# Windowed rotary attention and gated feed-forward, each with residual and normalisation

A Trainium2 kernel in raw Bass, and a series of changes to it. Each change is traced through the code, then its result is given.

The input is taken in eight blocks of 512 tokens, and `phase_a` runs attention for one block in 16 steps, four head groups times four query tiles, while the next block's projection and rotary stage are prepared. PE issues matmuls and transposes, ACT copies PSUM and takes exponentials, DVE does rotary products, score merging and normalisation, Pool computes low parts and inverse deviations, and SP issues the DMAs. Operands are split into a rounded high part and a low remainder, so that three products stand in for one full-precision product. Later phases run the gated feed-forward network from attention results kept in DRAM. Order between engines comes from counting semaphores whose wait values are mostly computed from block, step and tile numbers, over buffers many of which alternate between two slots.

## The inputs

The reference program's inputs, by name, type and shape:

~~~text
L0_attn_x: float32 [8, 512, 256]
L0_attn_Wqkv: float32 [256, 768]
L0_attn_Wout: float32 [256, 256]
L0_ffn_w1_w: float32 [1024, 256]
L0_ffn_w1_s: float32 [1024]
L0_ffn_w2_w: float32 [1024, 256]
L0_ffn_w2_s: float32 [1024]
L0_ffn_h1_w: float32 [1024, 1024]
L0_ffn_h1_s: float32 [1024]
L0_ffn_h2_w: float32 [1024, 1024]
L0_ffn_h2_s: float32 [1024]
L0_ffn_w3_w: float32 [256, 1024]
L0_ffn_w3_s: float32 [256]
~~~

## The kernel

This version passes the check below. Parts that the changes do not touch are left out, as marked.

~~~python
from contextlib import ExitStack
import numpy as np
import concourse.bass as bass
from concourse import mybir
ALU = mybir.AluOpType
ACT = mybir.ActivationFunctionType
AX = mybir.AxisListType
F32 = mybir.dt.float32
F32R = mybir.dt.float32r
U8 = mybir.dt.uint8
P = 128
NB = 8
TB = 512
NT = TB // P
D = 256
KD = D // P
H = 16
HD = D // H
HALF = HD // 2
HID = 1024
KH = HID // P
WINDOW = 128
EPS = 1e-5
GH = 4
NG = H // GH
STEPS = NG * NT
SLOT = 64
PARTS = 3 * HD
NST = 4
MASKED = 3e38
GLU_COLS = 2 * KD * P
HID_COLS = KH * P
W3_COLS = D
PACK = GLU_COLS + 2 * HID_COLS + W3_COLS
NPIECE = 4
PIECE = PACK // NPIECE
QKV_STEP = {1: 0, 3: 1, 7: 2, 10: 3}
STACK_STEP = {s: [s - 3] for s in range(3, 14)} | {14: [11, 12], 15: [13]}
LATE_STACK = {0: [14], 1: [15]}
SHARED_STEPS = (3, 4, 5, 7, 8, 9, 11, 12, 13, 15)
LAST_SHARED_STEPS = (3, 4, 5, 8, 9, 12, 13)
def shared_uses(b, s, first, flush):
    if first:
        return {7: 0, 11: 1, 15: 2}[s]
    before_block = len(SHARED_STEPS) * b - 7
    if flush:
        return before_block + LAST_SHARED_STEPS.index(s)
    return before_block + SHARED_STEPS.index(s)
def wait_count(eng, sem, count):
    if not isinstance(count, int) or count > 0:
        eng.wait_ge(sem, count)
def over_blocks(eng, block):
    block(0, 0, True, False)
    with eng.Fori(0, (NB - 2) // 2) as pair:
        for j in (1, 2):
            block(pair * 2 + j, j % 2, False, False)
    block(NB - 1, (NB - 1) % 2, False, True)
def build(nc, x, xT, wqkv, wout, wffn, s1, s2, sh1, sh2, s3, cos, sin, lower, upper, bias, ident, out):
    x_v = x.rearrange("(b t p) d -> b p t d", b=NB, t=NT)
    out_v = out.rearrange("(b t p) d -> b p t d", b=NB, t=NT)
    with ExitStack() as ctx:
        def scratch(name, shape, dt=F32):
            return nc.dram_tensor(name, shape, dt, kind="Internal").ap()
        w_hi_d = scratch("w_hi_d", (NB, P, PACK))
# ... lines 65 to 70 left out
        def sb(name, shape, dt=F32):
            size = int(np.prod(shape[1:])) * (1 if dt == U8 else 4)
            at = cursor[0]
            cursor[0] += (size + 31) // 32 * 32
            return nc.alloc_sbuf_tensor_at(name, shape, dt, offset=at)
        def bank(name):
            return ctx.enter_context(nc.psum_tensor(name, [P, 512], F32))
        def sem(name):
            return ctx.enter_context(nc.semaphore(name))
# ... lines 80 to 156 left out
        ps_score = [banks[3], banks[4]]
        ps_probT, ps_head, ps_shared = banks[5], banks[6], banks[7]
        ps_stack_r = ps_stack[:, :].bitcast(F32R)
        ps_gate, ps_up, ps_h = [banks[0], banks[1]], [banks[2], banks[3]], [banks[4], banks[5]]
        ps_oT = [banks[2], banks[3]]
        ps_y = [banks[6], banks[7]]
        N_CONST = 12
        const_in = sem("const_in")
        wattn_in = sem("wattn_in")
        const_set = sem("const_set")
        wattn_hi = sem("wattn_hi")
        wattn_split = sem("wattn_split")
        xT_in, xT_hi_ready, xT_ready = sem("xT_in"), sem("xT_hi_ready"), sem("xT_ready")
# ... lines 170 to 201 left out
        @block.sync
        def _(sp):
            sp.dma_start(xT_s[:], xT[0]).then_inc(xT_in, 16)
            sp.dma_start(wq_f[:], wqkv).then_inc(wattn_in, 16)
            sp.dma_start(wo_f[:], wout).then_inc(wattn_in, 16)
            for dst, src in ((ident_s, ident), (cos_s, cos), (sin_s, sin[0]), (nsin_s, sin[1]), (lower_s, lower),
                             (upper_s, upper), (bias_s, bias), (s1_s, s1), (s2_s, s2),
                             (sh1_s, sh1), (sh2_s, sh2), (s3_s, s3)):
                sp.dma_start(dst[:], src).then_inc(const_in, 16)
            def results(b, flush):
                sp.wait_ge(x1_ready, 2 * b + 2)
                sp.dma_start(x1_d[b], res[:]).then_inc(x1_out, 16)
                sp.wait_ge(shared_read, shared_uses(b + 1, 13, False, flush) + 1)
                sp.dma_start(x1T_d[b], x1T_s[:]).then_inc(x1T_out, 16)
            def phase_a(b, par, first, last):
                if not last:
                    sp.wait_ge(xT_ready, b + 1)
                    sp.dma_start(xT_s[:], xT[b + 1]).then_inc(xT_in, 16)
                wait_count(sp, x_in, 16 * b)
                sp.dma_start(x_s[par][:], x_v[b]).then_inc(x_in, 16)
                for q in range(NPIECE):
                    wait_count(sp, piece_lo_ready, NPIECE * b + q)
                    sp.dma_start(piece[:], wffn[b, :, q * PIECE:(q + 1) * PIECE]).then_inc(piece_in, 16)
                    sp.wait_ge(piece_lo_ready, NPIECE * b + q + 1)
                    sp.dma_start(w_hi_d[b, :, q * PIECE:(q + 1) * PIECE], piece_hi[:].bitcast(F32)).then_inc(piece_out, 16)
                    sp.dma_start(w_lo_d[b, :, q * PIECE:(q + 1) * PIECE], piece_lo[:].bitcast(F32)).then_inc(piece_out, 16)
                if not first:
                    results(b - 1, False)
# ... lines 230 to 247 left out
            def phase_b(b, load_next):
                if load_next:
                    sp.wait_ge(bx_ready, b + 1)
                    sp.dma_start(bx_s[:], x1T_d[b + 1]).then_inc(bx_in, 16)
                for m in range(KH):
                    sp.wait_ge(h1_ready, KH * b + m + 1)
                    sp.dma_start(h1_d[b, :, m, :], h1_s[m % 2][:]).then_inc(h1_out[m % 2], 16)
# ... lines 255 to 266 left out
            def load_h1(b, k):
                wait_count(sp, h1_split, KH * b + k - 3)
                sp.dma_start(h1_in[k % 4][:], h1_d[b, :, k, :]).then_inc(h1_in_s[k % 4], 16)
            def results_c(b):
                sp.wait_ge(y_ready, 2 * (b + 1))
                sp.dma_start(out_v[b], y_s[:]).then_inc(y_out, 16)
            for k in range(KH):
                load_h1(0, k)
            def phase_c(b, par, first, last):
                for k in range(KH):
                    if not last:
                        load_h1(b + 1, k)
                    if k == 5:
                        if not first:
                            results_c(b - 1)
                        wait_count(sp, y_sum, 2 * b)
                        sp.dma_start(x1_s[:], x1_d[b]).then_inc(x1_in, 16)
# ... lines 284 to 287 left out
        def _(pe):
            def qkv(b, t):
                if t == 0:
                    pe.wait_ge(xT_ready, b + 1)
                wait_count(pe, qk_read, NT * b + t)
                wait_count(pe, v_read, NT * b + t)
                for kc in range(KD):
                    xh = xT_hi[:, kc, t * P:(t + 1) * P]
                    xl = xT_lo[:, kc, t * P:(t + 1) * P]
                    for n, (a, w) in enumerate(((xh, wq_hi), (xh, wq_lo), (xl, wq_hi))):
                        first, last = kc == 0 and n == 0, kc == KD - 1 and n == 2
                        pe.matmul(ps_qk[:, :], a, w[:, kc, 0:2 * D], start=first, stop=last)
                        mm = pe.matmul(ps_v[:, 0:D], a, w[:, kc, 2 * D:3 * D], start=first, stop=last)
                mm.then_inc(qkv_done, 1)
            def stack_transpose(b, g):
                t, part = g // NST, g % NST
                wait_count(pe, stackT_read, STEPS * b + g)
                pe.wait_ge(stack_lo, 2 * (NT * b + t + 1))
                pe.wait_ge(stack_hi2, 2 * (NT * b + t + 1))
                flat = stack[t % 2][:].rearrange("p h s d -> p (h s d)")
                at = (part % 2) * H * SLOT + (part // 2) * 4 * P
                for j in range(4):
                    mm = pe.transpose(ps_stack_r[:, j * P:(j + 1) * P], flat[:, at + j * P:at + (j + 1) * P],
                                      ident_r[:, :])
                mm.then_inc(stackT_done, 1)
            def scores(b, par, s):
                hg, i = s // NT, s % NT
                if hg in (0, 2):
                    if i == 0:
                        pe.wait_ge(stackT_read, NST * NT * b + (NST * NT - 2 if hg == 0 else NST * NT))
                k0 = max(i - 1, 0) * P
                for j in range(2):
                    hp = 2 * hg + j
                    for r in range(2):
                        if j == 0:
                            wait_count(pe, merged, 2 * (STEPS * b + s - 1) + r + 1)
                        lo = SLOT * r
                        mm = pe.matmul(ps_score[r][:, j * 2 * P:(j + 1) * 2 * P],
                                       qT[par][lo:lo + PARTS, hp, i * P:(i + 1) * P],
                                       kT[par][lo:lo + PARTS, hp, k0:k0 + 2 * P], start=True, stop=True)
                        if j == 1:
                            mm.then_inc(score_done, 1)
            def prob_transpose(b, s):
                wait_count(pe, probT_read, STEPS * b + s)
                pe.wait_ge(exp_done, STEPS * b + s + 1)
                for c in range(GH):
                    mm = pe.transpose(ps_probT[:, c * P:(c + 1) * P], prob[s % 2][:, c, :], ident_s[:, :])
                mm.then_inc(probT_done, 1)
            def weigh(b, par, s, j):
                hg = s // NT
                if j == 0:
                    wait_count(pe, head_read, NG * b + hg)
                n = 2 * P if j < NT - 1 else P
                for c in range(GH):
                    mm = pe.matmul(ps_head[32 * c:32 * c + 32, j * P:j * P + n], v_s[par][:, j, hg * GH + c, :],
                                   probT[j % 2][:, c, 0:n], start=(j == 0), stop=(j == NT - 1),
                                   skip_group_check=True)
                mm.then_inc(head_done, 1)
            def weigh_behind(b, par, s):
                i = s % NT
                if i >= 1:
                    pe.wait_ge(probT_read, STEPS * b + s + 1)
                    weigh(b, par, s, i - 1)
                if i == NT - 1:
                    weigh(b, par, s, i)
            def to_tokens(b, hg, no):
                pe.wait_ge(head_read, NG * b + hg + 1)
                wait_count(pe, shared_read, no)
                for t in range(NT):
                    mm = pe.transpose(ps_shared[:, t * P:(t + 1) * P], headT[:, t * P:(t + 1) * P], ident_s[:, :])
                mm.then_inc(shared_done, 1)
            def turn(src, kc, no):
                pe.wait_ge(shared_read, no)
                for t in range(NT):
                    mm = pe.transpose(ps_shared[:, t * P:(t + 1) * P], src[:, t, kc * P:(kc + 1) * P], ident_s[:, :])
                mm.then_inc(shared_done, 1)
# ... lines 364 to 375 left out
            def shared(b, s, first, flush):
                if s not in SHARED_STEPS or (first and s not in (7, 11, 15)) or (flush and s not in LAST_SHARED_STEPS):
                    return
                no = shared_uses(b, s, first, flush)
                if s % 4 == 3:
                    if s == 3:
                        to_tokens(b - 1, NG - 1, no)
                    else:
                        to_tokens(b, s // 4 - 1, no)
                elif s in (4, 5):
                    turn(att, s - 4, no)
                elif s in (8, 9):
                    project(s - 8, no)
                else:
                    pe.wait_ge(x1_ready, 2 * b)
                    turn(res, s - 12, no)
            def phase_a(b, par, first, last):
                for s in range(STEPS):
                    scores(b, par, s)
                    if s in STACK_STEP and not last:
                        for g in STACK_STEP[s]:
                            stack_transpose(b + 1, g)
                    if s in LATE_STACK and not first:
                        for g in LATE_STACK[s]:
                            stack_transpose(b, g)
                    if s in QKV_STEP and not last:
                        qkv(b + 1, QKV_STEP[s])
                    if s >= 3:
                        weigh_behind(b, par, s - 3)
                    elif not first:
                        weigh_behind(b - 1, 1 - par, s - 3 + STEPS)
                    if s >= 2:
                        prob_transpose(b, s - 2)
                    elif not first:
                        prob_transpose(b - 1, s - 2 + STEPS)
                    shared(b, s, first, False)
            pe.wait_ge(wattn_split, 2)
            pe.wait_ge(const_set, 7)
            for t in range(NT):
                qkv(0, t)
                for part in range(NST):
                    stack_transpose(0, NST * t + part)
            over_blocks(pe, phase_a)
            for s in range(14):
# ... lines 420 to 423 left out
                shared(NB, s, False, True)
            pe.wait_ge(shared_read, shared_uses(NB, 13, False, True) + 1)
            def split_products(acc, w_hi, w_lo, a_hi, a_lo, start, stop):
                pe.matmul(acc, w_hi, a_hi, start=start, stop=False)
                pe.matmul(acc, w_hi, a_lo, start=False, stop=False)
                return pe.matmul(acc, w_lo, a_hi, start=False, stop=stop)
            def phase_b(b, first):
                pe.wait_ge(bx_ready, b + 1)
                for m in range(KH):
                    if first:
                        pe.wait_ge(wb_in[m], 32)
                    for u, (acc, done) in enumerate(((ps_gate, gate_done), (ps_up, up_done))):
                        wait_count(pe, (silu_ready, h0_ready)[u], KH * b + m - 1)
                        for kc in range(KD):
                            at = (u * KD + kc) * P
                            mm = split_products(acc[m % 2][:, :], wglu_hi[:, m, at:at + P], wglu_lo[:, m, at:at + P],
                                                bx_hi[:, kc, :], bx_lo[:, kc, :], kc == 0, kc == KD - 1)
                        mm.then_inc(done, 1)
                for m in range(KH):
                    if first:
# ... lines 444 to 457 left out
            def third(b, m):
                pe.wait_ge(h2_split, KH * b + m + 1)
                if m == 0:
                    wait_count(pe, oT_ready, KD * b)
                for kc in range(KD):
                    mm = split_products(ps_oT[kc][:, :], w3_hi[:, m, kc * P:(kc + 1) * P],
                                        w3_lo[:, m, kc * P:(kc + 1) * P], h2_hi[m % 2][:, :], h2_lo[m % 2][:, :],
                                        m == 0, m == KH - 1)
                mm.then_inc(w3_done, 1)
            def to_rows(b):
                pe.wait_ge(oT_ready, KD * (b + 1))
                for pair in range(2):
                    wait_count(pe, y_sum, 2 * b + pair)
                    for u in range(2):
                        t = 2 * pair + u
                        for kc in range(KD):
                            mm = pe.transpose(ps_y[pair][:, u * D + kc * P:u * D + (kc + 1) * P],
                                              oT_s[:, kc, t * P:(t + 1) * P], ident_s[:, :])
                    mm.then_inc(yT_done, 1)
            def phase_c(b, par, first, last):
                for m in range(KH):
# ... lines 479 to 481 left out
                    for k in range(KH):
                        if m == 0:
                            pe.wait_ge(h1_split, KH * b + k + 1)
                        mm = split_products(ps_h[m % 2][:, :], wh2_hi[:, m, k * P:(k + 1) * P],
                                            wh2_lo[:, m, k * P:(k + 1) * P], h1_hi[par][:, k, :],
                                            h1_lo[par][:, k, :], k == 0, k == KH - 1)
                    mm.then_inc(h2_mm, 1)
                    if first and m == 1:
                        pe.wait_ge(w3_in, 16 * 2 * KH)
# ... lines 491 to 500 left out
        def _(act):
            def split_x(b):
                act.wait_ge(xT_in, 16 * (b + 1))
                wait_count(act, qkv_done, NT * b)
                act.activation(xT_hi[:], xT_s[:], ACT.Copy).then_inc(xT_hi_ready, 1)
            def stage_v(b, par, t):
                act.wait_ge(qkv_done, NT * b + t + 1)
                wait_count(act, head_done, STEPS * (b - 1))
                act.activation(v_s[par][:, t, :, 0:HD], ps_v[:, 0:D].rearrange("p (h d) -> p h d", d=HD),
                               ACT.Copy).then_inc(v_read, 1)
            def stage_hi(b, t):
                act.wait_ge(rope_sum, NT * b + t + 1)
                wait_count(act, stackT_done, NST * (NT * b + t - 1))
                st = stack[t % 2]
                src = qk_s[t % 2][:].rearrange("p (h d) -> p h d", d=HD)
                act.activation(st[:, :, 0, :], src, ACT.Copy).then_inc(stack_hi, 1)
                act.activation(st[:, 0:H, 1, :], src[:, 0:H, :], ACT.Copy).then_inc(stack_hi2, 1)
                act.activation(st[:, H:2 * H, 2, :], src[:, H:2 * H, :], ACT.Copy).then_inc(stack_hi2, 1)
            def stack_out(b, par, g):
                t, part = g // NST, g % NST
                dst = (qT, kT)[part % 2][par]
                act.wait_ge(stackT_done, NST * NT * b + g + 1)
                if g == 0:
                    wait_count(act, score_done, 2 * STEPS * (b - 1))
                act.activation(dst[:, 4 * (part // 2):4 * (part // 2) + 4, t * P:(t + 1) * P],
                               ps_stack[:, :].rearrange("p (j n) -> p j n", n=P), ACT.Copy).then_inc(stackT_read, 1)
            def copy_scores(b, s):
                for r in range(2):
                    act.wait_ge(score_done, 2 * (STEPS * b + s) + r + 1)
                    wait_count(act, exp_done, STEPS * b + s - 1)
                    act.activation(merged_s[s % 2][:, r::2, :],
                                   ps_score[r][:, :].rearrange("p (h n) -> p h n", h=2)[:, :, P:2 * P],
                                   ACT.Copy).then_inc(copied, 1)
            def exponentials(b, s):
                act.wait_ge(low_ready, STEPS * b + s + 1)
                wait_count(act, probT_done, STEPS * b + s - 1)
                for c in range(GH):
                    a = act.activation(prob[s % 2][:, c, :], merged_s[s % 2][:, c, :], ACT.Exp,
                                       bias=low[s % 2][:, c:c + 1], scale=-1.0)
                a.then_inc(exp_done, 1)
            def head_out(b, hg, turned):
                act.wait_ge(head_done, STEPS * b + NT * hg + NT)
                wait_count(act, shared_done, turned)
                act.activation(headT[:, :], ps_head[:, :], ACT.Copy).then_inc(head_read, 1)
            def shared(b, s, first, flush):
                if first or s not in (4, 5, 12, 13):
                    return
                act.wait_ge(shared_done, shared_uses(b, s, first, flush) + 1)
                if s in (4, 5):
                    act.activation(attT_hi[:, s - 4, :], ps_shared[:, :], ACT.Copy).then_inc(shared_hi, 1)
                else:
                    if s == 12:
                        act.wait_ge(x1T_out, 16 * b)
                    act.activation(x1T_s[:, s - 12, :], ps_shared[:, :], ACT.Copy).then_inc(shared_read, 1)
            def phase_a(b, par, first, last):
                for s in range(STEPS):
                    if s % NT:
                        copy_scores(b, s)
                    if s == 0 and not last:
                        split_x(b + 1)
                    if s in STACK_STEP and not last:
                        for g in STACK_STEP[s]:
                            stack_out(b + 1, 1 - par, g)
                    if s in LATE_STACK and not first:
                        for g in LATE_STACK[s]:
                            stack_out(b, par, g)
                    if s - 1 in QKV_STEP and not last:
                        stage_v(b + 1, 1 - par, QKV_STEP[s - 1])
                        stage_hi(b + 1, QKV_STEP[s - 1])
                    if s % NT == 2:
                        if s >= 6:
                            head_out(b, s // NT - 1, 0 if first and s == 6 else shared_uses(b, s - 3, first, False) + 1)
                        elif not first:
                            head_out(b - 1, NG - 1, shared_uses(b - 1, 15, False, False) + 1)
                    shared(b, s, first, False)
                    exponentials(b, s)
            split_x(0)
            act.wait_ge(wattn_in, 32)
            act.activation(wq_hi[:], wq_f[:], ACT.Copy).then_inc(wattn_hi, 1)
            act.activation(wo_hi[:], wo_f[:], ACT.Copy).then_inc(wattn_hi, 1)
            for t in range(NT):
                stage_v(0, 0, t)
# ... lines 583 to 590 left out
            def split_bx(b):
                act.wait_ge(bx_in, 16 * (b + 1))
                wait_count(act, up_done, KH * b)
                act.activation(bx_hi[:], bx_s[:], ACT.Copy).then_inc(bx_hi_ready, 1)
            def h0_high(b, m):
                act.wait_ge(h0_ready, KH * b + m + 1)
                wait_count(act, h1_mm, KH * b)
                act.activation(h0_hi[:, m, :], h0_s[m % 2][:], ACT.Copy).then_inc(h0_hi_ready, 1)
# ... lines 599 to 619 left out
            def split_h1(b, par, k):
                act.wait_ge(h1_in_s[k % 4], 16 * (KH // 4 * b + k // 4 + 1))
                wait_count(act, h2_mm, KH * (b - 1))
                act.activation(h1_hi[par][:, k, :], h1_in[k % 4][:], ACT.Copy).then_inc(h1_hi_ready, 1)
            def out_features(b):
                act.wait_ge(w3_done, KH * (b + 1))
                for kc in range(KD):
                    act.activation(oT_s[:, kc, :], ps_oT[kc][:, :], ACT.Copy,
                                   scale=s3_s[:, kc:kc + 1]).then_inc(oT_ready, 1)
            def phase_c(b, par, first, last):
                for m in range(KH):
                    act.wait_ge(h2_mm, KH * b + m + 1)
# ... lines 632 to 635 left out
                    wait_count(act, w3_done, KH * b + m - 1)
                    act.activation(h2_hi[m % 2][:], h2_s[m % 2][:], ACT.Copy).then_inc(h2_hi_ready, 1)
                    if m == 0 and not first:
                        out_features(b - 1)
# ... lines 640 to 646 left out
        def _(dve):
            dve.memset(neg_half[:], -0.5).then_inc(const_set, 1)
            for st in stack:
                dve.memset(st[:, :, 3, :].bitcast(F32), 0.0).then_inc(const_set, 1)
            for v in v_s:
                dve.memset(v[:, :, :, HD:2 * HD], 1.0).then_inc(const_set, 1)
            dve.wait_ge(const_in, 16 * N_CONST)
            dve.tensor_copy(ident_r[:], ident_s[:]).then_inc(const_set, 1)
            dve.tensor_scalar(take_s[:], bias_s[:], 1.0, None, ALU.is_gt).then_inc(const_set, 1)
            dve.wait_ge(const_set, 7)
            def split_x(b):
                dve.wait_ge(xT_hi_ready, b + 1)
                dve.tensor_tensor(xT_lo[:], xT_s[:], xT_hi[:].bitcast(F32), ALU.subtract).then_inc(xT_ready, 1)
            def rope(b, t):
                dve.wait_ge(qkv_done, NT * b + t + 1)
                wait_count(dve, rope_sum, NT * b + t)
                x4 = ps_qk[:, :].rearrange("p (q h d) -> p q h d", q=2, d=HD)
                b4 = rope_b[:].rearrange("p (q h d) -> p q h d", q=2, d=HD)
                a3 = rope_a[:].rearrange("p (q g e) -> p q g e", q=2, e=HALF)
                x3 = ps_qk[:, :].rearrange("p (q g e) -> p q g e", q=2, e=HALF)
                dve.tensor_tensor(a3, x3, cos_s[:, t].unsqueeze(2).broadcast_to([P, 2, 2 * H, HALF]),
                                  ALU.mult).then_inc(rope_terms, 1)
                dve.tensor_tensor(b4[:, :, :, 0:HALF], x4[:, :, :, HALF:HD],
                                  nsin_s[:, t].unsqueeze(2).broadcast_to([P, 2, H, HALF]),
                                  ALU.mult).then_inc(rope_terms, 1)
                dve.tensor_tensor(b4[:, :, :, HALF:HD], x4[:, :, :, 0:HALF],
                                  sin_s[:, t].unsqueeze(2).broadcast_to([P, 2, H, HALF]),
                                  ALU.mult).then_inc(qk_read, 1)
                dve.wait_ge(rope_terms, 2 * (NT * b + t + 1))
                dve.wait_ge(qk_read, NT * b + t + 1)
                wait_count(dve, stack_hi2, 2 * (NT * b + t - 1))
                wait_count(dve, stack_lo, 2 * (NT * b + t - 1))
                dve.tensor_tensor(qk_s[t % 2][:], rope_a[:], rope_b[:], ALU.add).then_inc(rope_sum, 1)
            def merge(b, s):
                for r in range(2):
                    dst = merged_s[s % 2][:, r::2, :]
                    src = ps_score[r][:, :].rearrange("p (h n) -> p h n", h=2)[:, :, 0:P]
                    if s % NT == 0:
                        dve.wait_ge(score_done, 2 * (STEPS * b + s) + r + 1)
                        wait_count(dve, exp_done, STEPS * b + s - 1)
                        dve.tensor_tensor(dst, src, bias_s[:].unsqueeze(1).broadcast_to([P, 2, P]),
                                          ALU.add).then_inc(merged, 1)
                    else:
                        dve.wait_ge(copied, 2 * (NT - 1) * (NG * b + s // NT) + 2 * (s % NT - 1) + r + 1)
                        dve.nop(nofuse=True)
                        dve.copy_predicated(dst, take_s[:].unsqueeze(1).broadcast_to([P, 2, P]),
                                            src).then_inc(merged, 1)
                dve.wait_ge(merged, 2 * (STEPS * b + s) + 2)
                wait_count(dve, exp_done, STEPS * b + s - 1)
                dve.tensor_reduce(low[s % 2][:], merged_s[s % 2][:], AX.X, ALU.min).then_inc(low_ready, 1)
            def probs_out(b, s):
                i = s % NT
                src = ps_probT[:, :].rearrange("p (c n) -> p c n", n=P)
                dve.wait_ge(probT_done, STEPS * b + s + 1)
                wait_count(dve, head_done, STEPS * b + s - 1)
                op = dve.tensor_tensor(probT[i % 2][:, :, 0:P], src,
                                       lower_s[:].unsqueeze(1).broadcast_to([P, GH, P]), ALU.mult)
                if i:
                    op = dve.tensor_tensor(probT[(i - 1) % 2][:, :, P:2 * P], src,
                                           upper_s[:].unsqueeze(1).broadcast_to([P, GH, P]), ALU.mult)
                op.then_inc(probT_read, 1)
            def normalise(b, hg, no):
                dve.wait_ge(shared_done, no + 1)
                sums = ps_shared[:, :].rearrange("p (t c e) -> p t c e", c=GH, e=2 * HD)
                dve.reciprocal(denom[:], sums[:, :, :, HD]).then_inc(denom_ready, 1)
                dve.wait_ge(denom_ready, NG * b + hg + 1)
                dst = att[:].rearrange("p t (g c d) -> p t g c d", g=NG, d=HD)[:, :, hg]
                dve.tensor_tensor(dst, sums[:, :, :, 0:HD], denom[:].unsqueeze(3).broadcast_to([P, NT, GH, HD]),
                                  ALU.mult).then_inc(shared_read, 1)
            def residual(b, par, pair, no):
                dve.wait_ge(shared_done, no + 1)
                if pair == 0:
                    dve.wait_ge(x_in, 16 * (b + 1))
                    dve.wait_ge(x1_out, 16 * (b + 1))
                r = res[:, 2 * pair:2 * pair + 2, :]
                dve.tensor_tensor(r, ps_shared[:, :].rearrange("p (t d) -> p t d", t=2),
                                  x_s[par][:, 2 * pair:2 * pair + 2, :], ALU.add).then_inc(shared_read, 1)
                dve.wait_ge(shared_read, no + 1)
                statistics(res, pair, b, stats_ready, mean_ready)
            def statistics(src, pair, b, stats_sem, mean_sem):
                for u in range(2):
                    dve.bn_stats(stats[:, 2 * pair + u, :], src[:, 2 * pair + u, :]).then_inc(stats_sem, 1)
                dve.wait_ge(stats_sem, 2 * (2 * b + pair) + 2)
                dve.nop(nofuse=True)
                for u in range(2):
                    dve.bn_aggr(meanvar[:, 2 * pair + u, :], stats[:, 2 * pair + u, :]).then_inc(mean_sem, 1)
            def normed(src, dst, pair, b, rstd_sem, ready):
                dve.wait_ge(rstd_sem, 2 * b + pair + 1)
                for u in range(2):
                    t = 2 * pair + u
                    op = dve.tensor_scalar(dst[:, t, :], src[:, t, :], meanvar[:, t, 0:1], rstd[:, t:t + 1],
                                           ALU.subtract, ALU.mult)
                op.then_inc(ready, 1)
            def shared(b, par, s, first, flush):
                if s not in SHARED_STEPS or (first and s not in (7, 11, 15)) or (flush and s not in LAST_SHARED_STEPS):
                    return
                no = shared_uses(b, s, first, flush)
                if s == 3:
                    normalise(b - 1, NG - 1, no)
                elif s % 4 == 3:
                    normalise(b, s // 4 - 1, no)
                elif s in (4, 5):
                    dve.wait_ge(shared_hi, KD * (b - 1) + s - 3)
                    dve.tensor_tensor(attT_lo[:, s - 4, :], ps_shared[:, :], attT_hi[:, s - 4, :].bitcast(F32),
                                      ALU.subtract).then_inc(shared_read, 1)
                elif s in (8, 9):
                    residual(b - 1, 1 - par, s - 8, no)
            def phase_a(b, par, first, last):
                for s in range(STEPS):
                    merge(b, s)
                    if s == 0 and not last:
                        split_x(b + 1)
                    if s >= 2:
                        probs_out(b, s - 2)
                    elif not first:
                        probs_out(b - 1, s - 2 + STEPS)
                    if s in (10, 11) and not first:
                        normed(res, res, s - 10, b - 1, rstd_ready, x1_ready)
                    if s in QKV_STEP and not last:
                        rope(b + 1, QKV_STEP[s])
                    shared(b, par, s, first, False)
            split_x(0)
            dve.wait_ge(wattn_hi, 2)
            dve.tensor_tensor(wq_lo[:], wq_f[:], wq_hi[:].bitcast(F32), ALU.subtract).then_inc(wattn_split, 1)
            dve.tensor_tensor(wo_lo[:], wo_f[:], wo_hi[:].bitcast(F32), ALU.subtract).then_inc(wattn_split, 1)
            for t in range(NT):
                rope(0, t)
            over_blocks(dve, phase_a)
            for s in range(14):
                if s < 2:
# ... lines 777 to 780 left out
            def split_bx(b):
                dve.wait_ge(bx_hi_ready, b + 1)
                dve.tensor_tensor(bx_lo[:], bx_s[:], bx_hi[:].bitcast(F32), ALU.subtract).then_inc(bx_ready, 1)
            def h0_low(b, m):
                dve.wait_ge(h0_hi_ready, KH * b + m + 1)
                dve.tensor_tensor(h0_lo[:, m, :], h0_s[m % 2][:], h0_hi[:, m, :].bitcast(F32),
                                  ALU.subtract).then_inc(h0_split, 1)
            def phase_b(b, last):
                for m in range(KH):
                    dve.wait_ge(up_done, KH * b + m + 1)
# ... lines 791 to 804 left out
            def split_h1(b, par, k):
                dve.wait_ge(h1_hi_ready, KH * b + k + 1)
                dve.tensor_tensor(h1_lo[par][:, k, :], h1_in[k % 4][:], h1_hi[par][:, k, :].bitcast(F32),
                                  ALU.subtract).then_inc(h1_split, 1)
            def out_rows(b, pair):
                dve.wait_ge(yT_done, 2 * b + pair + 1)
                if pair == 0:
                    dve.wait_ge(x1_in, 16 * (b + 1))
                    dve.wait_ge(y_out, 16 * (b + 1))
                dve.tensor_tensor(y_s[:, 2 * pair:2 * pair + 2, :], ps_y[pair][:, :].rearrange("p (t d) -> p t d", t=2),
                                  x1_s[:, 2 * pair:2 * pair + 2, :], ALU.add).then_inc(y_sum, 1)
                dve.wait_ge(y_sum, 2 * b + pair + 1)
                statistics(y_s, pair, b, cstats_ready, cmean_ready)
            def phase_c(b, par, first, last):
                for m in range(KH):
                    dve.wait_ge(h2_hi_ready, KH * b + m + 1)
                    dve.tensor_tensor(h2_lo[m % 2][:], h2_s[m % 2][:], h2_hi[m % 2][:].bitcast(F32),
                                      ALU.subtract).then_inc(h2_split, 1)
                    if not last:
                        split_h1(b + 1, 1 - par, m)
# ... lines 825 to 831 left out
            for pair in range(2):
                out_rows(NB - 1, pair)
            for pair in range(2):
                normed(y_s, y_s, pair, NB - 1, crstd_ready, y_ready)
        @block.gpsimd
        def _(pool):
            def stack_low(b, t):
                st = stack[t % 2]
                src = qk_s[t % 2][:].rearrange("p (h d) -> p h d", d=HD)
                pool.wait_ge(stack_hi, NT * b + t + 1)
                pool.tensor_tensor(st[:, 0:H, 2, :], src[:, 0:H, :], st[:, 0:H, 0, :].bitcast(F32),
                                   ALU.subtract).then_inc(stack_lo, 1)
                pool.tensor_tensor(st[:, H:2 * H, 1, :], src[:, H:2 * H, :], st[:, H:2 * H, 0, :].bitcast(F32),
                                   ALU.subtract).then_inc(stack_lo, 1)
            def split_piece(b, q):
                pool.wait_ge(piece_in, 16 * (NPIECE * b + q + 1))
                wait_count(pool, piece_out, 32 * (NPIECE * b + q))
                pool.nop(nofuse=True)
                pool.tensor_scalar(piece_hi[:], piece[:], 1.0, 1.0, ALU.mult, ALU.mult).then_inc(piece_hi_ready, 1)
                pool.wait_ge(piece_hi_ready, NPIECE * b + q + 1)
                pool.tensor_tensor(piece_lo[:], piece[:], piece_hi[:].bitcast(F32),
                                   ALU.subtract).then_inc(piece_lo_ready, 1)
            def inverse_deviation(b, pair, mean_sem, step, ready):
                n = 5 * (2 * b + pair)
                ab = slice(2 * pair, 2 * pair + 2)
                v, y, t, r = vareps[:, ab], rstd0[:, ab], rsq[:, ab], rstd[:, ab]
                pool.wait_ge(mean_sem, 2 * (2 * b + pair) + 2)
                pool.nop(nofuse=True)
                pool.tensor_scalar(v, meanvar[:, ab, 1], EPS, None, ALU.add).then_inc(step, 1)
                pool.wait_ge(step, n + 1)
                pool.tensor_tensor(y, v, neg_half[:, ab], ALU.pow).then_inc(step, 1)
                pool.wait_ge(step, n + 2)
                pool.tensor_tensor(t, y, y, ALU.mult).then_inc(step, 1)
                pool.wait_ge(step, n + 3)
                pool.tensor_tensor(t, t, v, ALU.mult).then_inc(step, 1)
                pool.wait_ge(step, n + 4)
                pool.nop(nofuse=True)
                pool.tensor_scalar(t, t, -0.5, 1.5, ALU.mult, ALU.add).then_inc(step, 1)
                pool.wait_ge(step, n + 5)
                pool.tensor_tensor(r, y, t, ALU.mult).then_inc(ready, 1)
            def phase_a(b, par, first, last):
                split_piece(b, 0)
                if not last:
                    stack_low(b + 1, 0)
                    stack_low(b + 1, 1)
                split_piece(b, 1)
                if not last:
                    stack_low(b + 1, 2)
                if not first:
                    inverse_deviation(b - 1, 0, mean_ready, rstd_step, rstd_ready)
                    inverse_deviation(b - 1, 1, mean_ready, rstd_step, rstd_ready)
                split_piece(b, 2)
                if not last:
                    stack_low(b + 1, 3)
                split_piece(b, 3)
            for t in range(NT):
                stack_low(0, t)
            over_blocks(pool, phase_a)
            for pair in range(2):
                inverse_deviation(NB - 1, pair, mean_ready, rstd_step, rstd_ready)
            with pool.Fori(0, NB) as b:
                for pair in range(2):
                    inverse_deviation(b, pair, cmean_ready, crstd_step, crstd_ready)
def constants():
# ... lines 896 to 902 left out
    return {
        "cos": cos,
        "sin": np.stack([sin, -sin]),
        "lower": (row <= col).astype(np.float32),
        "upper": (row > col).astype(np.float32),
        "bias": np.where(col > row, np.float32(MASKED), np.float32(0)),
        "ident": np.eye(P, dtype=np.float32),
    }
def kernel(**inputs):
    import concourse.bacc as bacc
    from concourse.bass_utils import run_bass_kernel_spmd
    a = {k.removeprefix("L0_"): np.asarray(v) for k, v in inputs.items()}
    flat = a["attn_x"].reshape(NB * TB, D)
    def chunks(w, k):
        return w.reshape(-1, P, k, P).transpose(0, 3, 2, 1)
    packed = np.concatenate(
        [chunks(a["ffn_w1_w"], KD).reshape(KH, P, -1), chunks(a["ffn_w2_w"], KD).reshape(KH, P, -1),
         chunks(a["ffn_h1_w"], KH).reshape(KH, P, -1), chunks(a["ffn_h2_w"], KH).reshape(KH, P, -1),
         a["ffn_w3_w"].T.reshape(KH, P, D)], axis=2)
    by_chunk = lambda s: s.reshape(-1, P).T
    arrays = {
        "x": flat,
        "xT": flat.reshape(NB, TB, KD, P).transpose(0, 3, 2, 1),
        "wqkv": a["attn_Wqkv"].reshape(KD, P, 3 * D).transpose(1, 0, 2),
        "wout": a["attn_Wout"].reshape(KD, P, D).transpose(1, 0, 2),
        "wffn": packed,
        "s1": by_chunk(a["ffn_w1_s"]), "s2": by_chunk(a["ffn_w2_s"]),
        "sh1": by_chunk(a["ffn_h1_s"]), "sh2": by_chunk(a["ffn_h2_s"]), "s3": by_chunk(a["ffn_w3_s"]),
    } | constants()
    nc = bacc.Bacc("TRN2", target_bir_lowering=False, num_devices=1)
    feed, args = {}, {}
    for name, array in arrays.items():
        array = np.ascontiguousarray(array)
        feed[f"in_{name}"] = array
        args[name] = nc.dram_tensor(f"in_{name}", array.shape, mybir.dt.from_np(array.dtype), kind="ExternalInput").ap()
    out = nc.dram_tensor("out_0", (NB * TB, D), F32, kind="ExternalOutput").ap()
    build(nc, out=out, **args)
    r = run_bass_kernel_spmd(nc, [feed], core_ids=[0])
    return r.results[0]["out_0"].reshape(NB, TB, D)
~~~

## The check

Each version is built for the chip and then run in the instruction-level simulator with its race detector on. The run must end, and the outputs must be finite and agree with the reference within bounds. A version can fail by a data race (a PSUM bank conflict among them), a semaphore race, a deadlock, NaN or inf, wrong values, a read of memory that it has not written, or a refusal by the build. The simulator fills memory that was never written with NaN and refuses most reads of bytes that still belong to an earlier tile.

## Change 1, to the kernel above

~~~diff
--- before.py
+++ after.py
@@ -516,14 +516,14 @@
                 act.activation(st[:, :, 0, :], src, ACT.Copy).then_inc(stack_hi, 1)
                 act.activation(st[:, 0:H, 1, :], src[:, 0:H, :], ACT.Copy).then_inc(stack_hi2, 1)
                 act.activation(st[:, H:2 * H, 2, :], src[:, H:2 * H, :], ACT.Copy).then_inc(stack_hi2, 1)
-            def stack_out(b, par, g):
+            def stack_out(b, par, g, in_turn=(ps_stack,)):
                 t, part = g // NST, g % NST
                 dst = (qT, kT)[part % 2][par]
                 act.wait_ge(stackT_done, NST * NT * b + g + 1)
                 if g == 0:
                     wait_count(act, score_done, 2 * STEPS * (b - 1))
                 act.activation(dst[:, 4 * (part // 2):4 * (part // 2) + 4, t * P:(t + 1) * P],
-                               ps_stack[:, :].rearrange("p (j n) -> p j n", n=P), ACT.Copy).then_inc(stackT_read, 1)
+                               in_turn[g % len(in_turn)][:, :].rearrange("p (j n) -> p j n", n=P), ACT.Copy).then_inc(stackT_read, 1)
             def copy_scores(b, s):
                 for r in range(2):
                     act.wait_ge(score_done, 2 * (STEPS * b + s) + r + 1)
@@ -556,6 +556,10 @@
                 for s in range(STEPS):
                     if s % NT:
                         copy_scores(b, s)
+                    if s:
+                        exponentials(b, s - 1)
+                    elif not first:
+                        exponentials(b - 1, STEPS - 1)
                     if s == 0 and not last:
                         split_x(b + 1)
                     if s in STACK_STEP and not last:
~~~

The change makes ACT's `phase_a` call `exponentials` for the preceding step after `copy_scores`, keeping the call that closes each step, and lets `stack_out` select its source from `in_turn`, by default `ps_stack` alone. Two things are to be checked: whether `exp_done` advances exactly once per step, as its waits count, and whether `stack_out` still reads the bank that `stack_transpose` fills.

In ACT's `phase_a` each step still closes with `exponentials(b, s)`, and the added `exponentials(b, s - 1)` issues the preceding step again. One call writes four channels of `prob[s % 2]` and adds 1 to `exp_done`. In block 0, step 0 writes `prob[0]`; step 1 issues `copy_scores(0, 1)` and writes `prob[0]` again. Before that second write ACT waits for `score_done` 3 and 4 and `low_ready` 1. The `probT_done` and `exp_done` counts come to -1 and 0, so `wait_count` emits nothing. `score_done` goes back to `merged`, and `merge(0, 0)` waits for no exponential. The two writes of `prob[0]` are unordered, a data race.

`exp_done` also reaches 2 on step 0's exponentials alone, ahead of what its waits count. The repeated write stores equal values, but this count would harm a chip. It is met later.

`in_turn` has length 1, so `g % len(in_turn)` is 0 and the source is `ps_stack`. `stack_transpose` fills `ps_stack_r`, a bitcast of it. That place holds.

Verdict: it fails with a data race.

Result: the version failed with a data race.

~~~text
RaceCondition: Single-core race (core 0)
WRITE(prob0_88) without proper synchronization with prior op WRITE(prob0_88) which is Activation instruction #37, but this WRITE is only synchronized with Activation instructions through #34.
Prior Instruction I-5151 : ACT Activation wait:S[low_ready]>=1 out=[dt.float32@prob0_88_set:[[512, 128], [1, 128]]] in=[dt.float32@merged_s0_84_set:[[512, 128], [1, 128]], dt.float32@low0_86_set:[[4, 128], [1, 1]], -1, 0] func=ActivationFunctionType.Exp 
Current Instruction I-5160 : ACT Activation wait:S[low_ready]>=1 out=[dt.float32@prob0_88_set:[[512, 128], [1, 128]]] in=[dt.float32@merged_s0_84_set:[[512, 128], [1, 128]], dt.float32@low0_86_set:[[4, 128], [1, 1]], -1, 0] func=ActivationFunctionType.Exp 
~~~

## Change 2, to the kernel above

~~~diff
--- before.py
+++ after.py
@@ -55,7 +55,7 @@
         for j in (1, 2):
             block(pair * 2 + j, j % 2, False, False)
     block(NB - 1, (NB - 1) % 2, False, True)
-def build(nc, x, xT, wqkv, wout, wffn, s1, s2, sh1, sh2, s3, cos, sin, lower, upper, bias, ident, out):
+def build(nc, x, xT, wqkv, wout, wffn, s1, s2, sh1, sh2, s3, cos, sin, lower, upper, bias, take, ident, out):
     x_v = x.rearrange("(b t p) d -> b p t d", b=NB, t=NT)
     out_v = out.rearrange("(b t p) d -> b p t d", b=NB, t=NT)
     with ExitStack() as ctx:
@@ -160,7 +160,7 @@
         ps_gate, ps_up, ps_h = [banks[0], banks[1]], [banks[2], banks[3]], [banks[4], banks[5]]
         ps_oT = [banks[2], banks[3]]
         ps_y = [banks[6], banks[7]]
-        N_CONST = 12
+        N_CONST = 13
         const_in = sem("const_in")
         wattn_in = sem("wattn_in")
         const_set = sem("const_set")
@@ -205,7 +205,7 @@
             sp.dma_start(wq_f[:], wqkv).then_inc(wattn_in, 16)
             sp.dma_start(wo_f[:], wout).then_inc(wattn_in, 16)
             for dst, src in ((ident_s, ident), (cos_s, cos), (sin_s, sin[0]), (nsin_s, sin[1]), (lower_s, lower),
-                             (upper_s, upper), (bias_s, bias), (s1_s, s1), (s2_s, s2),
+                             (upper_s, upper), (bias_s, bias), (take_s, take), (s1_s, s1), (s2_s, s2),
                              (sh1_s, sh1), (sh2_s, sh2), (s3_s, s3)):
                 sp.dma_start(dst[:], src).then_inc(const_in, 16)
             def results(b, flush):
@@ -410,7 +410,7 @@
                         prob_transpose(b - 1, s - 2 + STEPS)
                     shared(b, s, first, False)
             pe.wait_ge(wattn_split, 2)
-            pe.wait_ge(const_set, 7)
+            pe.wait_ge(const_set, 6)
             for t in range(NT):
                 qkv(0, t)
                 for part in range(NST):
@@ -652,8 +652,6 @@
                 dve.memset(v[:, :, :, HD:2 * HD], 1.0).then_inc(const_set, 1)
             dve.wait_ge(const_in, 16 * N_CONST)
             dve.tensor_copy(ident_r[:], ident_s[:]).then_inc(const_set, 1)
-            dve.tensor_scalar(take_s[:], bias_s[:], 1.0, None, ALU.is_gt).then_inc(const_set, 1)
-            dve.wait_ge(const_set, 7)
             def split_x(b):
                 dve.wait_ge(xT_hi_ready, b + 1)
                 dve.tensor_tensor(xT_lo[:], xT_s[:], xT_hi[:].bitcast(F32), ALU.subtract).then_inc(xT_ready, 1)
@@ -846,7 +844,7 @@
             def split_piece(b, q):
                 pool.wait_ge(piece_in, 16 * (NPIECE * b + q + 1))
                 wait_count(pool, piece_out, 32 * (NPIECE * b + q))
-                pool.nop(nofuse=True)
+                pool.nop()
                 pool.tensor_scalar(piece_hi[:], piece[:], 1.0, 1.0, ALU.mult, ALU.mult).then_inc(piece_hi_ready, 1)
                 pool.wait_ge(piece_hi_ready, NPIECE * b + q + 1)
                 pool.tensor_tensor(piece_lo[:], piece[:], piece_hi[:].bitcast(F32),
@@ -906,6 +904,7 @@
         "lower": (row <= col).astype(np.float32),
         "upper": (row > col).astype(np.float32),
         "bias": np.where(col > row, np.float32(MASKED), np.float32(0)),
+        "take": (col > row).astype(np.uint8),
         "ident": np.eye(P, dtype=np.float32),
     }
 def kernel(**inputs):
~~~

The change loads `take_s` from a host-built uint8 array instead of computing it on DVE, lowers the `const_set` count, and drops `nofuse=True` from the nop in `split_piece`. Two things are to be checked: whether every constant, `take_s` included, is complete before its readers pass their waits, and whether the `piece_hi` write still waits on both `piece_in` and `piece_out`.

SP's list now has 13 entries of 16 each, and `dve.wait_ge(const_in, 16 * N_CONST)` asks for 208, the full sum. `take_s` is read by `copy_predicated` on DVE itself, behind that wait. Its ones stand at `col > row`, where `bias` holds `MASKED`, the places `is_gt` selected. `const_set` rises once for `neg_half`, twice over `stack`, twice over `v_s` and once for `ident_r`. `pe.wait_ge(const_set, 6)` needs all six, and the sixth starts behind the 208, so PE's `ident_s` is complete too. DVE no longer writes `take_s`, so its dropped wait for 7 guards nothing else that DVE reads. Pool reads `neg_half` behind `mean_ready`, which DVE raises after waiting for PE's `shared_done`, and PE has passed the 6 by then.

For piece n = `NPIECE * b + q`, Pool waits for `piece_in` 16(n + 1) and `piece_out` 32n. SP loads piece n only after `piece_lo_ready` n, so one load is open at a time, and 32n is two stores of 16 for every earlier piece. Both waits precede `tensor_scalar` in Pool's stream, and the nop between carries no condition of its own. The Trainium skill's page "PSUM — Partial Sum Buffer" calls the GpSimdE queue strict FIFO. The `piece_hi` write starts with both counts reached.

Verdict: it passes the check.

Result: the version passed the check.

## Change 3, on top of change 2

~~~diff
--- before.py
+++ after.py
@@ -302,8 +302,8 @@
             def stack_transpose(b, g):
                 t, part = g // NST, g % NST
                 wait_count(pe, stackT_read, STEPS * b + g)
-                pe.wait_ge(stack_lo, 2 * (NT * b + t + 1))
-                pe.wait_ge(stack_hi2, 2 * (NT * b + t + 1))
+                pe.wait_ge(stack_lo, NT * b + t + 1)
+                pe.wait_ge(stack_hi2, NT * b + t + 1)
                 flat = stack[t % 2][:].rearrange("p h s d -> p (h s d)")
                 at = (part % 2) * H * SLOT + (part // 2) * 4 * P
                 for j in range(4):
@@ -315,18 +315,16 @@
                 if hg in (0, 2):
                     if i == 0:
                         pe.wait_ge(stackT_read, NST * NT * b + (NST * NT - 2 if hg == 0 else NST * NT))
-                k0 = max(i - 1, 0) * P
                 for j in range(2):
-                    hp = 2 * hg + j
-                    for r in range(2):
-                        if j == 0:
-                            wait_count(pe, merged, 2 * (STEPS * b + s - 1) + r + 1)
-                        lo = SLOT * r
-                        mm = pe.matmul(ps_score[r][:, j * 2 * P:(j + 1) * 2 * P],
+                    wait_count(pe, merged, 2 * (STEPS * b + s - 1) + j + 1)
+                    for h2 in range(2):
+                        lo = SLOT * h2
+                        hp = 2 * hg + j
+                        k0 = max(i - 1, 0) * P
+                        mm = pe.matmul(ps_score[j][:, h2 * 2 * P:(h2 + 1) * 2 * P],
                                        qT[par][lo:lo + PARTS, hp, i * P:(i + 1) * P],
                                        kT[par][lo:lo + PARTS, hp, k0:k0 + 2 * P], start=True, stop=True)
-                        if j == 1:
-                            mm.then_inc(score_done, 1)
+                    mm.then_inc(score_done, 1)
             def prob_transpose(b, s):
                 wait_count(pe, probT_read, STEPS * b + s)
                 pe.wait_ge(exp_done, STEPS * b + s + 1)
@@ -525,11 +523,11 @@
                 act.activation(dst[:, 4 * (part // 2):4 * (part // 2) + 4, t * P:(t + 1) * P],
                                ps_stack[:, :].rearrange("p (j n) -> p j n", n=P), ACT.Copy).then_inc(stackT_read, 1)
             def copy_scores(b, s):
-                for r in range(2):
-                    act.wait_ge(score_done, 2 * (STEPS * b + s) + r + 1)
+                for j in range(2):
+                    act.wait_ge(score_done, 2 * (STEPS * b + s) + j + 1)
                     wait_count(act, exp_done, STEPS * b + s - 1)
-                    act.activation(merged_s[s % 2][:, r::2, :],
-                                   ps_score[r][:, :].rearrange("p (h n) -> p h n", h=2)[:, :, P:2 * P],
+                    act.activation(merged_s[s % 2][:, 2 * j:2 * j + 2, :],
+                                   ps_score[j][:, :].rearrange("p (h n) -> p h n", h=2)[:, :, P:2 * P],
                                    ACT.Copy).then_inc(copied, 1)
             def exponentials(b, s):
                 act.wait_ge(low_ready, STEPS * b + s + 1)
@@ -676,17 +674,17 @@
                 wait_count(dve, stack_lo, 2 * (NT * b + t - 1))
                 dve.tensor_tensor(qk_s[t % 2][:], rope_a[:], rope_b[:], ALU.add).then_inc(rope_sum, 1)
             def merge(b, s):
-                for r in range(2):
-                    dst = merged_s[s % 2][:, r::2, :]
-                    src = ps_score[r][:, :].rearrange("p (h n) -> p h n", h=2)[:, :, 0:P]
+                for j in range(2):
+                    dst = merged_s[s % 2][:, 2 * j:2 * j + 2, :]
+                    src = ps_score[j][:, :].rearrange("p (h n) -> p h n", h=2)[:, :, 0:P]
                     if s % NT == 0:
-                        dve.wait_ge(score_done, 2 * (STEPS * b + s) + r + 1)
+                        dve.wait_ge(score_done, 2 * (STEPS * b + s) + j + 1)
                         wait_count(dve, exp_done, STEPS * b + s - 1)
                         dve.tensor_tensor(dst, src, bias_s[:].unsqueeze(1).broadcast_to([P, 2, P]),
                                           ALU.add).then_inc(merged, 1)
                     else:
-                        dve.wait_ge(copied, 2 * (NT - 1) * (NG * b + s // NT) + 2 * (s % NT - 1) + r + 1)
-                        dve.nop(nofuse=True)
+                        dve.wait_ge(copied, 2 * (NT - 1) * (NG * b + s // NT) + 2 * (s % NT - 1) + j + 1)
+                        dve.nop()
                         dve.copy_predicated(dst, take_s[:].unsqueeze(1).broadcast_to([P, 2, P]),
                                             src).then_inc(merged, 1)
                 dve.wait_ge(merged, 2 * (STEPS * b + s) + 2)
@@ -725,7 +723,7 @@
                 for u in range(2):
                     dve.bn_stats(stats[:, 2 * pair + u, :], src[:, 2 * pair + u, :]).then_inc(stats_sem, 1)
                 dve.wait_ge(stats_sem, 2 * (2 * b + pair) + 2)
-                dve.nop(nofuse=True)
+                dve.nop()
                 for u in range(2):
                     dve.bn_aggr(meanvar[:, 2 * pair + u, :], stats[:, 2 * pair + u, :]).then_inc(mean_sem, 1)
             def normed(src, dst, pair, b, rstd_sem, ready):
@@ -854,7 +852,7 @@
                 ab = slice(2 * pair, 2 * pair + 2)
                 v, y, t, r = vareps[:, ab], rstd0[:, ab], rsq[:, ab], rstd[:, ab]
                 pool.wait_ge(mean_sem, 2 * (2 * b + pair) + 2)
-                pool.nop(nofuse=True)
+                pool.nop()
                 pool.tensor_scalar(v, meanvar[:, ab, 1], EPS, None, ALU.add).then_inc(step, 1)
                 pool.wait_ge(step, n + 1)
                 pool.tensor_tensor(y, v, neg_half[:, ab], ALU.pow).then_inc(step, 1)
@@ -863,7 +861,7 @@
                 pool.wait_ge(step, n + 3)
                 pool.tensor_tensor(t, t, v, ALU.mult).then_inc(step, 1)
                 pool.wait_ge(step, n + 4)
-                pool.nop(nofuse=True)
+                pool.nop()
                 pool.tensor_scalar(t, t, -0.5, 1.5, ALU.mult, ALU.add).then_inc(step, 1)
                 pool.wait_ge(step, n + 5)
                 pool.tensor_tensor(r, y, t, ALU.mult).then_inc(ready, 1)
~~~

The change groups scores in `ps_score` by head pair instead of row half, lowers the `stack_lo` and `stack_hi2` counts in `stack_transpose`, and drops `nofuse=True` from several nops. Two things are to be checked: whether `scores`, `copy_scores` and `merge` agree on each bank's heads, and whether the lowered counts cover both writes per tile behind each semaphore.

`scores` writes pair `2 * hg + j` into `ps_score[j]`, and column half `h2` takes rows from `SLOT * h2`. A pair holds two 64-row heads, so this is head 4·hg + 2j + h2. `copy_scores` and `merge` move it to channel 2j + h2, and the three agree. Each bank does take matmuls from row tiles at partitions 0 and 64 with no wait between, a PSUM collision. PE reaches it only in `over_blocks(pe, phase_a)`, after all 16 `stack_transpose` calls of block 0.

In those, tile 0 waits for `stack_lo` 1 and `stack_hi2` 1. Pool raises `stack_lo` twice per tile, first for `st[:, 0:H, 2, :]`, then for `st[:, H:2 * H, 1, :]`. Part 0 has `at` 0 and reads query heads, which the first increments cover. Part 1 has `at` = `H * SLOT` = 1024 and reads key heads 0 to 7, whose slot 1 is Pool's second write. The remaining wait, `stackT_read` 1, comes from ACT. Nothing orders this read of `stack[0]` behind that write: a data race.

Verdict: it fails with a data race.

Result: the version failed with a data race.

~~~text
RaceCondition: Single-core race (core 0)
READ(stack0_73) without proper synchronization with prior op WRITE(stack0_73) which is Pool instruction #7, but this READ is only synchronized with Pool instructions through #6.
Prior Instruction I-9195 :  PL TensorTensor out=[dt.float32r@stack0_73_set+1040:[[2048, 128], [64, 16], [1, 16]]] in=[dt.float32@qk_s0_82_set+256:[[512, 128], [1, 256]], dt.float32@stack0_73_set+1024:[[2048, 128], [64, 16], [1, 16]]] op=AluOpType.subtract  update:S[stack_lo]++1
Current Instruction I-777 :  PE Matmult wait:S[stack_hi2]>=1 out=[dt.float32r@bank2_set:[[512, 128], [1, 128]]] in=[dt.float32r@ident_r_62_set:[[128, 128], [1, 128]], dt.float32r@stack0_73_set+1024:[[2048, 128], [1, 128]]] start_tensor_calc=True stop_tensor_calc=True is_transpose=True tile_size=(128, 128) tile_position=(0, 0) 
~~~

## Change 4, on top of change 2

~~~diff
--- before.py
+++ after.py
@@ -315,18 +315,16 @@
                 if hg in (0, 2):
                     if i == 0:
                         pe.wait_ge(stackT_read, NST * NT * b + (NST * NT - 2 if hg == 0 else NST * NT))
-                k0 = max(i - 1, 0) * P
                 for j in range(2):
-                    hp = 2 * hg + j
-                    for r in range(2):
-                        if j == 0:
-                            wait_count(pe, merged, 2 * (STEPS * b + s - 1) + r + 1)
-                        lo = SLOT * r
-                        mm = pe.matmul(ps_score[r][:, j * 2 * P:(j + 1) * 2 * P],
+                    wait_count(pe, merged, 2 * (STEPS * b + s - 1) + j + 1)
+                    for h2 in range(2):
+                        lo = SLOT * h2
+                        hp = 2 * hg + j
+                        k0 = max(i - 1, 0) * P
+                        mm = pe.matmul(ps_score[j][:, h2 * 2 * P:(h2 + 1) * 2 * P],
                                        qT[par][lo:lo + PARTS, hp, i * P:(i + 1) * P],
                                        kT[par][lo:lo + PARTS, hp, k0:k0 + 2 * P], start=True, stop=True)
-                        if j == 1:
-                            mm.then_inc(score_done, 1)
+                    mm.then_inc(score_done, 1)
             def prob_transpose(b, s):
                 wait_count(pe, probT_read, STEPS * b + s)
                 pe.wait_ge(exp_done, STEPS * b + s + 1)
@@ -525,11 +523,11 @@
                 act.activation(dst[:, 4 * (part // 2):4 * (part // 2) + 4, t * P:(t + 1) * P],
                                ps_stack[:, :].rearrange("p (j n) -> p j n", n=P), ACT.Copy).then_inc(stackT_read, 1)
             def copy_scores(b, s):
-                for r in range(2):
-                    act.wait_ge(score_done, 2 * (STEPS * b + s) + r + 1)
+                for j in range(2):
+                    act.wait_ge(score_done, 2 * (STEPS * b + s) + j + 1)
                     wait_count(act, exp_done, STEPS * b + s - 1)
-                    act.activation(merged_s[s % 2][:, r::2, :],
-                                   ps_score[r][:, :].rearrange("p (h n) -> p h n", h=2)[:, :, P:2 * P],
+                    act.activation(merged_s[s % 2][:, 2 * j:2 * j + 2, :],
+                                   ps_score[j][:, :].rearrange("p (h n) -> p h n", h=2)[:, :, P:2 * P],
                                    ACT.Copy).then_inc(copied, 1)
             def exponentials(b, s):
                 act.wait_ge(low_ready, STEPS * b + s + 1)
@@ -676,16 +674,16 @@
                 wait_count(dve, stack_lo, 2 * (NT * b + t - 1))
                 dve.tensor_tensor(qk_s[t % 2][:], rope_a[:], rope_b[:], ALU.add).then_inc(rope_sum, 1)
             def merge(b, s):
-                for r in range(2):
-                    dst = merged_s[s % 2][:, r::2, :]
-                    src = ps_score[r][:, :].rearrange("p (h n) -> p h n", h=2)[:, :, 0:P]
+                for j in range(2):
+                    dst = merged_s[s % 2][:, 2 * j:2 * j + 2, :]
+                    src = ps_score[j][:, :].rearrange("p (h n) -> p h n", h=2)[:, :, 0:P]
                     if s % NT == 0:
-                        dve.wait_ge(score_done, 2 * (STEPS * b + s) + r + 1)
+                        dve.wait_ge(score_done, 2 * (STEPS * b + s) + j + 1)
                         wait_count(dve, exp_done, STEPS * b + s - 1)
                         dve.tensor_tensor(dst, src, bias_s[:].unsqueeze(1).broadcast_to([P, 2, P]),
                                           ALU.add).then_inc(merged, 1)
                     else:
-                        dve.wait_ge(copied, 2 * (NT - 1) * (NG * b + s // NT) + 2 * (s % NT - 1) + r + 1)
+                        dve.wait_ge(copied, 2 * (NT - 1) * (NG * b + s // NT) + 2 * (s % NT - 1) + j + 1)
                         dve.nop(nofuse=True)
                         dve.copy_predicated(dst, take_s[:].unsqueeze(1).broadcast_to([P, 2, P]),
                                             src).then_inc(merged, 1)
@@ -844,7 +842,7 @@
             def split_piece(b, q):
                 pool.wait_ge(piece_in, 16 * (NPIECE * b + q + 1))
                 wait_count(pool, piece_out, 32 * (NPIECE * b + q))
-                pool.nop()
+                pool.nop(nofuse=True)
                 pool.tensor_scalar(piece_hi[:], piece[:], 1.0, 1.0, ALU.mult, ALU.mult).then_inc(piece_hi_ready, 1)
                 pool.wait_ge(piece_hi_ready, NPIECE * b + q + 1)
                 pool.tensor_tensor(piece_lo[:], piece[:], piece_hi[:].bitcast(F32),
~~~

The change groups scores in `ps_score` by head pair `j` instead of row half `r`, in `scores`, `copy_scores` and `merge`, and restores `nofuse=True` in `split_piece`. Two things are to be checked: whether the matmuls at partitions 0 and 64 may write one bank back to back, and whether `score_done`, `copied` and `merged` still guard each bank and `merged_s` slice.

For each `j` the loop over `h2` issues two matmuls into `ps_score[j]`, columns 0 to 255 and 256 to 511. Their operands are rows `lo:lo + PARTS` of `qT` and `kT` with `lo` 0 and 64, so they sit on different row tiles of the array. Both outputs cover 128 partitions, all four quadrants of one bank. The only wait inside the loop over `j`, on `merged`, stands before the pair. The Trainium skill's page "PSUM — Partial Sum Buffer" states that different row tiles must not write one bank and quadrant at the same time, that disjoint columns do not help, and that software has to order them. The first pair, block 0, step 0, `j` 0, already breaks this, and a chip would raise a collision error.

`score_done` rises after the second matmul of each bank, and `copy_scores` and `merge` wait for bank `j`'s own count. The next step's write waits for that bank's `merged`, which in later tiles follows its `copied`. Channels `2 * j:2 * j + 2` are disjoint. These counts order readers against PE, but not PE's two writes.

Verdict: it fails with a data race.

Result: the version failed with a data race.

~~~text
PsumBankConflict: PSUM bank conflict (core 0): PE WRITE(bank3) and the earlier PE WRITE(bank3) both use PSUM bank 3, partitions 0-31, and nothing orders them: the earlier instruction is PE instruction #113 and engine PE is only synchronized with PE instructions through #108. PSUM collision: two Tensor Engine matmuls from different row tiles (stationary operands at SBUF partitions 0 and 64, tiling mode 64x128) write the same PSUM bank quadrant (partitions 0-127 and 0-127) without ordering. The PE array runs different row tiles of one tiling mode concurrently; on trn2 this is NRT error 1004 (PSUM_COLLISION) at 4 or more fp32 columns per matmul and silently wrong sums at 1-2 columns. Order the two with a semaphore wait, or put them on different banks. (neuron-cc's scheduler fences such pairs, in a pass concourse does not run; Tile serializes the accesses to each PSUM bank.)
[cut]
~~~

## Change 5, to the kernel above

~~~diff
--- before.py
+++ after.py
@@ -765,9 +765,11 @@
                     if s in QKV_STEP and not last:
                         rope(b + 1, QKV_STEP[s])
                     shared(b, par, s, first, False)
-            split_x(0)
-            dve.wait_ge(wattn_hi, 2)
-            dve.tensor_tensor(wq_lo[:], wq_f[:], wq_hi[:].bitcast(F32), ALU.subtract).then_inc(wattn_split, 1)
+            for kc in range(KD):
+                dve.wait_ge(wattn_hi, kc + 1)
+                dve.tensor_tensor(wq_lo[:, kc], wq_f[:, kc], wq_hi[:, kc].bitcast(F32),
+                                  ALU.subtract).then_inc(wattn_split, 1)
+            dve.wait_ge(wattn_hi, 3)
             dve.tensor_tensor(wo_lo[:], wo_f[:], wo_hi[:].bitcast(F32), ALU.subtract).then_inc(wattn_split, 1)
             for t in range(NT):
                 rope(0, t)
@@ -835,6 +837,15 @@
                 normed(y_s, y_s, pair, NB - 1, crstd_ready, y_ready)
         @block.gpsimd
         def _(pool):
+            def split_x(b):
+                pool.wait_ge(xT_hi_ready, b + 1)
+                pool.tensor_tensor(xT_lo[:], xT_s[:], xT_hi[:].bitcast(F32), ALU.subtract).then_inc(xT_ready, 1)
+            def rotate(b, t):
+                pool.wait_ge(rope_terms, 2 * (NT * b + t + 1))
+                pool.wait_ge(qk_read, NT * b + t + 1)
+                wait_count(pool, stack_hi2, 2 * (NT * b + t - 1))
+                wait_count(pool, stack_lo, 2 * (NT * b + t - 1))
+                pool.tensor_tensor(qk_s[t % 2][:], rope_a[:], rope_b[:], ALU.add).then_inc(rope_sum, 1)
             def stack_low(b, t):
                 st = stack[t % 2]
                 src = qk_s[t % 2][:].rearrange("p (h d) -> p h d", d=HD)
@@ -870,21 +881,19 @@
                 pool.wait_ge(step, n + 5)
                 pool.tensor_tensor(r, y, t, ALU.mult).then_inc(ready, 1)
             def phase_a(b, par, first, last):
-                split_piece(b, 0)
                 if not last:
-                    stack_low(b + 1, 0)
-                    stack_low(b + 1, 1)
-                split_piece(b, 1)
-                if not last:
-                    stack_low(b + 1, 2)
-                if not first:
-                    inverse_deviation(b - 1, 0, mean_ready, rstd_step, rstd_ready)
-                    inverse_deviation(b - 1, 1, mean_ready, rstd_step, rstd_ready)
-                split_piece(b, 2)
-                if not last:
-                    stack_low(b + 1, 3)
-                split_piece(b, 3)
+                    split_x(b + 1)
+                for t in range(NT):
+                    if t == 2 and not first:
+                        for pair in range(2):
+                            inverse_deviation(b - 1, pair, mean_ready, rstd_step, rstd_ready)
+                    if not last:
+                        rotate(b + 1, t)
+                        stack_low(b + 1, t)
+                    split_piece(b, t)
+            split_x(0)
             for t in range(NT):
+                rotate(0, t)
                 stack_low(0, t)
             over_blocks(pool, phase_a)
             for pair in range(2):
~~~

The change adds `split_x` and the rotary addition (`rotate`) to Pool, reorders its `phase_a`, and has DVE split `wq_lo` per chunk behind new `wattn_hi` counts. Two things are to be checked: whether the increments of `wattn_hi` and `wattn_split` match their waits, and whether `xT_lo` and `qk_s` are each written, and `xT_ready` and `rope_sum` raised, once per block or tile.

ACT raises `wattn_hi` on the copies into `wq_hi` and `wo_hi`, which makes 2, and then enters its `stage_v` loop. DVE's loop over `kc` passes at 1 and 2, raises `wattn_split` to 2, and stops at `dve.wait_ge(wattn_hi, 3)`. Behind that line stands `rope(0, 0)`, so `rope_terms` stays 0. Pool's `rotate(0, 0)` waits for `rope_terms` 2, so `rope_sum` and `stack_lo` stay 0. PE, let through by `wattn_split` 2, runs `qkv(0, 0)` and stops in `stack_transpose(0, 0)` at `stack_lo` 2, leaving `qkv_done` at 1. On ACT, `stage_v(0, 0, 1)` needs `qkv_done` 2 and `stage_hi` needs `rope_sum` 1, so ACT cannot move to raise `wattn_hi`. No other printed line raises it either. SP waits too, since Pool never gets to `split_piece`.

`rope` keeps its own addition beside `rotate`, so `qk_s` is written and `rope_sum` raised twice per tile. DVE's `phase_a` keeps `split_x(b + 1)`, doubling `xT_lo` and `xT_ready` from block 1. Both faults lie behind DVE's wait for 3, so the deadlock is met first.

Verdict: it deadlocks.

Result: the version deadlocked.

~~~text
DeadlockException: Deadlock detected!
simulate(): machine quiescent with 21 timeline(s) still parked — deadlock:
  core 0 I-173: parked on SemWait { wait: SyncWait { sync_type: semaphore, id: 141, ant_name: Some("piece_lo_ready"), wait_mode: sem_ge_imm, wait_value: Some(1), wait_reg: None }, receive_overhead_ns: 0 }
  core 0 I-5092: parked on SemWait { wait: SyncWait { sync_type: semaphore, id: 113, ant_name: Some("rope_sum"), wait_mode: sem_ge_imm, wait_value: Some(1), wait_reg: None }, receive_overhead_ns: 8 }
  core 0 I-5093: parked on DeviceAcquire { device: Engine { engine: Activation, component: WAIT_STAGE }, role: OTHER, parts: DeviceParts { mask: 65535, mode: 0 } }
  core 0 I-5094: parked on DeviceAcquire { device: Engine { engine: Activation, component: WAIT_STAGE }, role: OTHER, parts: DeviceParts { mask: 65535, mode: 0 } }
[cut]
~~~

## Change 6, on top of change 2

~~~diff
--- before.py
+++ after.py
@@ -525,11 +525,11 @@
                 act.activation(dst[:, 4 * (part // 2):4 * (part // 2) + 4, t * P:(t + 1) * P],
                                ps_stack[:, :].rearrange("p (j n) -> p j n", n=P), ACT.Copy).then_inc(stackT_read, 1)
             def copy_scores(b, s):
-                for r in range(2):
-                    act.wait_ge(score_done, 2 * (STEPS * b + s) + r + 1)
+                for j in range(2):
+                    act.wait_ge(score_done, 2 * (STEPS * b + s) + j + 1)
                     wait_count(act, exp_done, STEPS * b + s - 1)
-                    act.activation(merged_s[s % 2][:, r::2, :],
-                                   ps_score[r][:, :].rearrange("p (h n) -> p h n", h=2)[:, :, P:2 * P],
+                    act.activation(merged_s[s % 2][:, 2 * j:2 * j + 2, :],
+                                   ps_score[j][:, :].rearrange("p (h n) -> p h n", h=2)[:, :, P:2 * P],
                                    ACT.Copy).then_inc(copied, 1)
             def exponentials(b, s):
                 act.wait_ge(low_ready, STEPS * b + s + 1)
@@ -676,16 +676,16 @@
                 wait_count(dve, stack_lo, 2 * (NT * b + t - 1))
                 dve.tensor_tensor(qk_s[t % 2][:], rope_a[:], rope_b[:], ALU.add).then_inc(rope_sum, 1)
             def merge(b, s):
-                for r in range(2):
-                    dst = merged_s[s % 2][:, r::2, :]
-                    src = ps_score[r][:, :].rearrange("p (h n) -> p h n", h=2)[:, :, 0:P]
+                for j in range(2):
+                    dst = merged_s[s % 2][:, 2 * j:2 * j + 2, :]
+                    src = ps_score[j][:, :].rearrange("p (h n) -> p h n", h=2)[:, :, 0:P]
                     if s % NT == 0:
-                        dve.wait_ge(score_done, 2 * (STEPS * b + s) + r + 1)
+                        dve.wait_ge(score_done, 2 * (STEPS * b + s) + j + 1)
                         wait_count(dve, exp_done, STEPS * b + s - 1)
                         dve.tensor_tensor(dst, src, bias_s[:].unsqueeze(1).broadcast_to([P, 2, P]),
                                           ALU.add).then_inc(merged, 1)
                     else:
-                        dve.wait_ge(copied, 2 * (NT - 1) * (NG * b + s // NT) + 2 * (s % NT - 1) + r + 1)
+                        dve.wait_ge(copied, 2 * (NT - 1) * (NG * b + s // NT) + 2 * (s % NT - 1) + j + 1)
                         dve.nop(nofuse=True)
                         dve.copy_predicated(dst, take_s[:].unsqueeze(1).broadcast_to([P, 2, P]),
                                             src).then_inc(merged, 1)
@@ -844,7 +844,7 @@
             def split_piece(b, q):
                 pool.wait_ge(piece_in, 16 * (NPIECE * b + q + 1))
                 wait_count(pool, piece_out, 32 * (NPIECE * b + q))
-                pool.nop()
+                pool.nop(nofuse=True)
                 pool.tensor_scalar(piece_hi[:], piece[:], 1.0, 1.0, ALU.mult, ALU.mult).then_inc(piece_hi_ready, 1)
                 pool.wait_ge(piece_hi_ready, NPIECE * b + q + 1)
                 pool.tensor_tensor(piece_lo[:], piece[:], piece_hi[:].bitcast(F32),
~~~

The change makes `copy_scores` and `merge` place `ps_score[j]` into adjacent channels `2 * j:2 * j + 2` of `merged_s` instead of alternate ones, and restores `nofuse=True` in `split_piece`. Two things are to be checked: whether `score_done`, `copied` and `merged` still order each bank's accesses, and whether each `merged_s` channel holds the head that `weigh` pairs with it in `v_s`.

`scores` raises `score_done` with the `j` = 1 matmul of bank 0 and then of bank 1, 2 per step. The new index `j` in `copy_scores` and `merge` runs over 0 and 1 and selects `ps_score[j]` behind the same counts, `+ j + 1`. `copied` and `merged` rise once per bank, slices 0:2 and 2:4 of `merged_s` are disjoint, and the `low` reduction waits for both. The order of accesses holds. The nop in `split_piece` leaves both its waits in front.

In `scores` bank `r` holds row half `r`, and column block `j` holds pair `2 * hg + j`. A pair's halves are consecutive 64-wide head slots, so bank r, block j is head 4·hg + 2j + r. The new copies send bank 0, blocks 0 and 1, to channels 0 and 1, that is heads +0 and +2. Bank 1 fills channels 2 and 3 with heads +1 and +3. `weigh` multiplies channel `c` by `v_s[par][:, j, hg * GH + c, :]`, so heads +1 and +2 of every group are weighted with each other's probabilities. The output values are wrong.

Verdict: it gives wrong values.

Result: the version gave wrong values.

~~~text
output 0 (8, 512, 256): relative error 5.526e-01 (under 2e-2 is asked for); farthest at (1, 67, 93): -1.492279052734375 for 3.405056953430176
~~~
